# A change to a kernel

A Trainium2 kernel in raw Bass. Each change is traced through the code before it is run; then its result is given, and at the end why.

## The inputs

From the reference program:

~~~python
kernel_name = 'mk_flamingo_gated_d1_seqx_r8_4a3878'
~~~

The reference program's inputs, by name, type and shape:

~~~text
x: float32 [16, 128, 128]
ctx_1024: float32 [16, 128, 128]
g_xattn: float32 [1]
g_ffn: float32 [1]
L0_xattn_Wq: float32 [128, 128]
L0_xattn_bq: float32 [128]
L0_xattn_Wk: float32 [128, 128]
L0_xattn_bk: float32 [128]
L0_xattn_Wv: float32 [128, 128]
L0_xattn_bv: float32 [128]
L0_xattn_Wo: float32 [128, 128]
L0_xattn_bo: float32 [128]
L0_ffn_gate_w: float32 [128, 8]
L0_ffn_gate_b: float32 [8]
L0_ffn_w1: float32 [8, 128, 512]
L0_ffn_b1: float32 [8, 512]
L0_ffn_w2: float32 [8, 512, 128]
L0_ffn_b2: float32 [8, 128]
~~~

## The kernel

This version passes the check below. Parts that the changes do not touch are left out, as marked.

~~~python
import numpy as np
import concourse.bass as bass
from concourse import mybir
from contextlib import ExitStack
SEQS, QLEN, D = 16, 128, 128
HEADS, HD = 16, 8
EXPERTS, HID = 8, 512
TOKENS = SEQS * QLEN
P = 128
CHUNK = 4
CT = CHUNK * QLEN
CHUNKS = SEQS // CHUNK
# ... lines 13 to 15 left out
HALVES = 2
ROWS = 64
RING = 2
NPART = 3
VW = HD + 1
VZ = 2 * VW
HC = HID // P
CAP = TOKENS + P
TILES = TOKENS // P + EXPERTS - 1
XW = D + EXPERTS
RW = 144
SCALE_AT, SHIFT_AT, TOKEN_AT = XW, XW + 1, XW + 2
# ... lines 28 to 36 stand in the diff
LATE_PACK = (("wo", D), ("wog", EXPERTS), ("gate_w", EXPERTS), ("centre", P), ("wo_rows", D), ("bo_col", 1),
             ("expert_no", EXPERTS), ("region", EXPERTS), ("upto", EXPERTS * EXPERTS), ("tiles_no", TILES),
             ("token_no", SEQS), ("row_no", 1), ("spare", RW))
HALF_PACK = (("identb", P), ("before", P))
ROW_PACK = (("bo", D), ("bog", EXPERTS), ("gate_b", EXPERTS), ("gates", 2))
TERM_PARTS = {"q": (0, 1, 2, 0, 1, 0), "k": (0, 0, 0, 1, 1, 2)}
def build(nc, io):
# ... lines 44 to 48 left out
    with ExitStack() as ctx:
        def sb(name, shape, dt=fp32):
            return ctx.enter_context(nc.sbuf_tensor(name, shape, dt))
        def sem(name):
            return ctx.enter_context(nc.semaphore(name))
# ... lines 54 to 56 left out
        def field(pack, fields, name, width=None):
            at = 0
# ... lines 59 to 65 left out
        (_, wog, gate_w, centre, wo_rows, bo_col, expert_no, region, upto, tiles_no, token_no, row_no, spare) = (
            field("late", LATE_PACK, n) for n, _ in LATE_PACK)
        upto = upto.rearrange("p (e f) -> p e f", e=EXPERTS)
        identb, before = (field("half", HALF_PACK, n) for n, _ in HALF_PACK)
        box = field("row", ROW_PACK, "bo", XW)
        _, bog, gate_b, gate_in = (field("row", ROW_PACK, n) for n, _ in ROW_PACK)
        gates = sb("gates", [P, 2])
        junk = sb("junk", [P, 1])
        onesb = sb("onesb", [P, P], bf16)
# ... lines 75 to 77 left out
        routed = sb("routed", [P, SEQS, RW])
# ... lines 79 to 96 left out
        oT = [sb(f"oT{u}", [P, HALVES, P]) for u in range(2)]
        rsum = sb("rsum", [P, PAIRS, 2])
        heads_out = sb("heads_out", [P, PAIRS, 2, HD])
        headsT = sb("headsT", [P, P])
# ... lines 101 to 108 stand in the diff
        count_i = sb("count_i", [P, EXPERTS], i32)
        full, ends, adjust, left, behind = (sb(n, [P, EXPERTS]) for n in ("full", "ends", "adjust", "left", "behind"))
        done = sb("done", [P, EXPERTS + 1])
# ... lines 112 to 118 left out
        tab = sb("tab", [1, 2 * TILES], i32)
        R, LOADS = 6, 12
# ... lines 121 to 134 left out
        pairs = [ctx.enter_context(nc.psum_tensor(f"pair{i}", [P, 2 * CT], fp32)) for i in range(3)]
        act_bank, dve_bank = (ctx.enter_context(nc.psum_tensor(f"bank{i}", [P, CT], fp32)) for i in (6, 7))
        bank = [pair[:, k * CT:(k + 1) * CT] for pair in pairs for k in range(2)]
        bank += [act_bank[:, :], dve_bank[:, :]]
        pv_out = act_bank[:, 0:HALVES * P].rearrange("p (t q) -> p t q", t=HALVES)
        heads_turned = act_bank[:, 256:384]
        max_turned = act_bank[0:4 * PAIRS, 384:384 + P // 2].bitcast(bf16)
# ... lines 142 to 148 stand in the diff
        s_cin = [sem(f"ctx_{c}_loaded") for c in range(CHUNKS)]
        s_slots = [sem(f"other_slots_{c}_filled") for c in range(CHUNKS)]
        s_clear = {n: sem(f"{n}_stack_cleared") for n in "kq"}
# ... lines 152 to 166 left out
        s_s2, s_exp, s_pv, s_ot, s_ott = (sem(n) for n in (
            "shifted_halves_ready", "probs_halves_ready", "pv_done", "pv_evacuated", "pv_transposed"))
        s_rs, s_norm, s_ht, s_htc, s_wo, s_x1 = (sem(n) for n in (
            "sums_inverted", "heads_normalised", "heads_transposed", "headsT_ready", "output_projected", "x1_ready"))
        s_st2, s_ag2, s_veps2, s_rstd2 = (sem(n) for n in ("x1_stats_ready", "x1_moments_ready", "x1_veps_ready", "x1_rstd_ready"))
        s_shift, s_gexp, s_oh, s_rank, s_routed = (sem(n) for n in (
            "gate_logits_shifted", "gate_exp_ready", "choice_ready", "ranks_ready", "row_places_ready"))
        s_scat, s_scat_last = sem("first_rows_scattered"), sem("last_rows_scattered")
        s_base = sem("next_group_bases_ready")
# ... lines 176 to 184 left out
        class Order:
            def __init__(self, eng, s):
                self.eng, self.sem, self.n, self.at = eng, s, 0, {}
# ... lines 188 to 190 left out
            def mark(self, ins, what):
                self.n += 1
                ins.then_inc(self.sem, 1)
                self.at[what] = self.n
            def need(self, what):
                self.eng.wait_ge(self.sem, self.at[what])
# ... lines 197 to 209 left out
        ROUTE, PLACE = {9: 0, 13: 1}, {11: 0}
# ... lines 211 to 225 left out
        home = {use: k % 3 for k, use in enumerate(uses)}
        ahead = {use: uses[k - 3] if k >= 3 else ("start", k, 0) for k, use in enumerate(uses)}
        for k, s in enumerate(range(SEQS - LAG_S2, SEQS)):
            for t, last in enumerate((("score", SEQS - 1, 0), ("shifted", SEQS - LAG_S2 - 1, 1))):
                home["shifted", s, t] = home[last]
                ahead["shifted", s, t] = ("shifted", s - 1, t) if k else last
        spare_pair = home["score", SEQS - 1, 1]
# ... lines 233 to 239 stand in the diff
                return bank[{"k": (0, 3), "q": (2, 5)}[n][c]]
            return bank[2 * home[n, c, 0]]
        def turned_bank(c):
            return bank[(1, 4)[c]] if c < 2 else bank[2 * home["k", c, 0] + 1]
# ... lines 244 to 250 stand in the diff
            return bank[5 + (t - EARLY + 1) % 2][:, 0:D]
        block = ctx.enter_context(nc.Block())
        @block.sync
        def _(sp):
            def load_x(c):
                sp.dma_start(x[:, chunk(c), 0:D], io["x"][:, chunk(c), :]).then_inc(s_xin[c], 16)
            def load_ctx(c):
                sp.dma_start(ctxT[:, c * CT:(c + 1) * CT], io["ctxT"][:, c * CT:(c + 1) * CT]).then_inc(s_cin[c], 16)
            def slots(c):
                zeros = io["zeros"].to_broadcast([2 * HD, PAIRS * CT])
                for n, slot, source in (("k", 6, io["minus"]), ("k", 7, zeros), ("q", 6, zeros), ("q", 7, zeros)):
                    sp.dma_start(stack[n][slot:P:SLOTS, c].rearrange("r g t -> r (g t)"), source).then_inc(s_slots[c], 16)
            def fill(n, c, k):
                if k == 0:
                    sp.wait_ge(s_high[n], c + 1)
                elif k == 1 and c == 0:
                    sp.wait_ge(s_mid[n], 1)
                else:
                    sp.wait_ge(s_low[n], c + 1)
                for s in range(TERMS):
                    if TERM_PARTS[n][s] == k:
                        sp.dma_start(stack[n][s:P:SLOTS, c], part[n][c % RING][:, k, :]).then_inc(s_stack[n][c], 16)
# ... lines 273 to 280 left out
            sp.wait_ge(s_clear["k"], 1)
            sp.dma_start(kst[6:P:32, 0].rearrange("r g t -> r (g t)"), io["minus"][0:2 * HD:4, :]).then_inc(s_slots[0], 16)
            sp.wait_ge(s_clear["q"], 1)
# ... lines 284 to 289 left out
            def padding():
                sp.dma_start(b2g[:, :, :].rearrange("p e d -> p (e d)"), io["b2"].to_broadcast([P, EXPERTS * D])).then_inc(s_b2, 16)
                sp.wait_ge(s_late, 16)
                fronts = rows_dram[0:EXPERTS * CAP, :].rearrange("(e r) w -> r e w", r=CAP)[0:P]
                sp.dma_start(fronts, spare.unsqueeze(1).to_broadcast([P, EXPERTS, RW])).then_inc(s_spare, 16)
                sp.dma_start(rows_dram[EXPERTS * CAP:EXPERTS * CAP + P, :], spare).then_inc(s_spare, 16)
# ... lines 296 to 298 left out
            for m in range(ACT_ROWS, SEQS):
                c, u = seq_of(m)
                sp.wait_ge(s_mtc, m + 1)
                sp.dma_start(qst[6:P:32, c, :, u], nmaxT[m % 2][:, :]).then_inc(s_mrow[m % 4], 16)
                if m in later:
                    later[m]()
# ... lines 305 to 323 stand in the diff
            order = Order(pool, s_pool)
            G = nc.gpsimd
            order.after(G.memset(power[:, :], -0.5))
# ... lines 327 to 330 left out
            def powers(c):
# ... lines 332 to 336 left out
                G.tensor_tensor(std[:, chunk(c)], veps[:, chunk(c)], rstd[:, chunk(c)], ALU.mult).then_inc(s_shift1, 1)
            def normalise(c):
                wait(pool, s_xt, c - RING + 1)
                for b in range(CHUNK):
                    at = c * CHUNK + b
                    ins = G.tensor_scalar(xn[c % RING][:, b, :], x[:, at, 0:D], rstd[:, at:at + 1], shift[:, at:at + 1],
                                          ALU.mult, ALU.add)
                ins.then_inc(s_xn["pool"], 1)
# ... lines 345 to 351 left out
            def add_bias(c):
# ... lines 353 to 357 left out
                G.tensor_tensor(x[:, chunk(c), :], x[:, chunk(c), :], box.unsqueeze(1).to_broadcast([P, CHUNK, XW]), ALU.add)\
                 .then_inc(s_xb, 1)
            def powers2(g):
                pool.wait_ge(s_veps2, g + 1)
# ... lines 362 to 370 stand in the diff
                order.after(G.tensor_copy(nmax[n % 2][:, :, 0, :], smax[n % 2][:, :, :]))
                G.tensor_tensor(nmax[n % 2][:, :, 1, :], smax[n % 2][:, :, :], nmax[n % 2][:, :, 0, :], ALU.subtract)\
                 .then_inc(s_nm, 1)
            def gate_b2():
                pool.wait_ge(s_b2, 16)
                G.tensor_scalar(b2g[:, :, :].rearrange("p e d -> p (e d)"), b2g[:, :, :].rearrange("p e d -> p (e d)"),
                                gates[:, 1:2], 0.0, ALU.mult, ALU.add).then_inc(s_b2g, 1)
# ... lines 378 to 409 left out
            powers2(1)
            split_max(13)
            scatter((0, 1))
# ... lines 413 to 421 stand in the diff
            def find_tokens(t):
                if t == EARLY:
                    pool.wait_ge(s_again, 1)
# ... lines 425 to 436 left out
        def _(act):
            A = nc.scalar.activation
            act.dma_start(packs["first"][:, :], io["first"]).then_inc(s_first, 16)
# ... lines 440 to 444 left out
            act.dma_start(packs["row"][:, :], io["row"].to_broadcast([P, packs["row"].shape[1]])).then_inc(s_row, 16)
# ... lines 446 to 460 left out
            def values(c):
                act.wait_ge(s_v, c + 1)
                for r in range(2):
                    at = r * (VZ + VW)
                    ins = A(vall[:, chunk(c), :, at:at + HD].rearrange("p b j d -> p (b j) d"),
                            value_bank(c).rearrange("p (m r d) -> p m r d", r=2, d=HD)[:, :, r, :], ACT.Copy)
                ins.then_inc(s_vc, 1)
# ... lines 468 to 493 left out
            def gate_exp(g):
                act.wait_ge(s_shift, g + 1)
                A(escore[:, group(g), :], shifted[:, group(g), :], ACT.Exp).then_inc(s_gexp, 1)
# ... lines 497 to 504 left out
            def copy_heads(h, turned=heads_turned):
                wait(act, s_wo, h)
# ... lines 507 to 545 left out
            exponent(14, 0)
            act.wait_ge(s_pv, 14)
            copy_sums(13)
# ... lines 549 to 556 stand in the diff
            act.wait_ge(s_ht, 14)
            copy_heads(13, late_heads)
            act.wait_ge(s_pv, 16)
# ... lines 560 to 567 left out
            def scale_rows(t):
                act.wait_ge(s_tile[t % LOADS], 16 * (t // LOADS + 1))
                wait(act, s_tt, t - R + 1)
                A(scaled[t % R], rows[t][:, 0:D], ACT.Identity, bias=rows[t][:, SHIFT_AT:SHIFT_AT + 1],
                  scale=rows[t][:, SCALE_AT:SCALE_AT + 1]).then_inc(s_z, 1)
            def turn_rows(t):
                act.wait_ge(s_tt, t + 1)
                wait(act, s_up, t - R + 1)
                A(rowsT[t % R], bank[0][:, 0:P], ACT.Copy).then_inc(s_ttc, 1)
            def relu(t):
                act.wait_ge(s_up, t + 1)
                wait(act, s_down, t - R + 1)
                for c in range(HC if t < EARLY else HC - 1):
                    ins = A(hidT[t % R][:, c, :], bank[1 + t % 2][:, c * P:(c + 1) * P], ACT.Relu,
                            bias=w1cur[t % R][:, HID + c:HID + c + 1])
                ins.then_inc(s_ra, 1)
            act.wait_ge(s_taba, 1)
# ... lines 585 to 592 stand in the diff
                    scale_rows(t + 1)
                if t < TILES:
# ... lines 595 to 600 left out
        def _(dve):
            order = Order(dve, s_chain)
            V = nc.vector
# ... lines 604 to 610 stand in the diff
            V.memset(routed[:, :, SCALE_AT:RW], 0.0)
            def first_stats(c):
                dve.wait_ge(s_xin[c], 16)
                for b in range(c * CHUNK, (c + 1) * CHUNK):
                    ins = V.bn_stats(stats[:, b, :], x[:, b, 0:D])
                order.after(ins)
                for b in range(c * CHUNK, (c + 1) * CHUNK):
                    ins = V.bn_aggr(mv[:, b, :], stats[:, b, :])
                order.after(ins)
                V.tensor_scalar(veps[:, chunk(c)], mv[:, chunk(c), 1], EPS, None, ALU.add).then_inc(s_veps, 1)
            def take_rest(n, c):
                dve.wait_ge(s_high[n], c + 1)
                wait(dve, s_low[n], c - RING + 1)
                V.scalar_tensor_tensor(out=rest[n][c % RING][:, :], in0=front_bank(n, c), scalar=bk if n == "k" else bq,
                                       in1=part[n][c % RING][:, 0, :], op0=ALU.add, op1=ALU.subtract).then_inc(s_rest[n], 1)
            def low_part(n):
                dve.wait_ge(s_mid[n], 1)
                V.tensor_tensor(part[n][0][:, 2, :], rest[n][0][:, :], part[n][0][:, 1, :], ALU.subtract).then_inc(s_low[n], 1)
            def x_gate(c, where):
                V.tensor_tensor(x[:, chunk(c), D:XW], where.rearrange("p (t e) -> p t e", e=EXPERTS),
                                std[:, chunk(c)].unsqueeze(2).to_broadcast([P, CHUNK, EXPERTS]), ALU.mult).then_inc(s_xg, 1)
            first_stats(0)
            dve.wait_ge(s_rstd, 1)
            for b in range(CHUNK - 1):
                ins = V.tensor_scalar(xn[0][:, b, :], x[:, b, 0:D], mv[:, b, 0:1], rstd[:, b:b + 1], ALU.subtract, ALU.mult)
            ins.then_inc(s_xn["dve"], 1)
# ... lines 637 to 640 left out
            V.tensor_copy(gwc[:, :], bank[7][:, 0:EXPERTS]).then_inc(s_gwc, 1)
# ... lines 642 to 649 left out
            def first_gates():
# ... lines 651 to 653 left out
                V.tensor_copy(bog, bank[7][:, 16:24]).then_inc(s_wog, 1)
# ... lines 655 to 659 left out
            def maxima(q, t):
                if t == 0:
                    wait(dve, s_nm, q - 1)
                dve.wait_ge(s_s1, HALVES * q + t + 1)
# ... lines 664 to 666 left out
            def moments(j):
                dve.wait_ge(s_x1, j + 1)
                V.bn_stats(stats2[:, j, :], routed[:, j, 0:D]).then_inc(s_st2, 1)
            def gather_moments(j):
# ... lines 671 to 683 stand in the diff
                order.mark(V.tensor_tensor(logit[:, of, :], routed[:, of, D:XW], wide(rstd2[:, of]), ALU.mult), "logit")
# ... lines 685 to 714 stand in the diff
                order.need("apart")
                order.mark(V.scalar_tensor_tensor(out=lead[:, of], in0=escore[:, of, 1], scalar=0.0, in1=apart[:, of],
                                                  op0=ALU.is_gt, op1=ALU.mult), "lead")
# ... lines 718 to 728 stand in the diff
                V.reduce_sum(esum[:, of], escore[:, of, :], axis=AX.X)
                V.scalar_tensor_tensor(out=w_a[:, of], in0=lead[:, of], scalar=0.0, in1=escore[:, of, 1],
                                       op0=ALU.is_gt, op1=ALU.mult)
                order.mark(V.scalar_tensor_tensor(out=w_b[:, of], in0=lead[:, of], scalar=0.0, in1=escore[:, of, 0],
                                                  op0=ALU.is_le, op1=ALU.mult), "sums")
            def invert_sums(g):
                of = group(g)
                order.need("sums")
                V.reciprocal(erec[:, of], esum[:, of])
                order.mark(V.tensor_tensor(weight[:, of], w_a[:, of], w_b[:, of], ALU.add), "weight")
            def weigh_rows(g):
                of = group(g)
                order.need("weight")
                order.mark(V.tensor_tensor(weight[:, of], weight[:, of], erec[:, of], ALU.mult), "weight")
            def scale_rows(g):
                of = group(g)
                order.need("weight")
                order.mark(V.tensor_tensor(routed[:, of, SCALE_AT], weight[:, of], rstd2[:, of], ALU.mult), "scale")
            def shift_rows(g):
                of = group(g)
# ... lines 749 to 781 stand in the diff
                order.mark(V.reduce_sum(place[:, of], hit[:, of, :], axis=AX.X), "place")
            def round_places(g):
# ... lines 784 to 794 stand in the diff
                order.after(V.tensor_tensor(tab8[:, :, :], upto, of_each.unsqueeze(1).to_broadcast(E88), ALU.mult))
                order.after(V.reduce_sum(ends[:, :], tab8[:, :, :], axis=AX.X))
                order.after(V.tensor_tensor(past[:, 0:tiles, :], ends[:, :].unsqueeze(1).to_broadcast(shape),
                                            tiles_no[:, 0:tiles].unsqueeze(2).to_broadcast(shape), ALU.is_le))
                order.after(V.reduce_sum(tile_e[:, 0:tiles], past[:, 0:tiles, :], axis=AX.X))
                if tiles == LATE:
                    V.tensor_tensor(past_limit[:, :, :], past[:, :, :], limit_step[:, :].unsqueeze(1).to_broadcast(shape), ALU.mult)
                order.after(V.tensor_tensor(past[:, 0:tiles, :], past[:, 0:tiles, :],
# ... lines 803 to 810 stand in the diff
            def count_full():
                order.need("count")
                order.mark(V.tensor_copy(full[:, :], count_i[:, :]), "full")
# ... lines 814 to 839 left out
                order.mark(V.tensor_scalar(tab[:, 0:EARLY], tile_e[0:1, 0:EARLY], float(EXPERTS - 1), None, ALU.min), "tab")
            def write_starts():
# ... lines 842 to 844 left out
                V.tensor_tensor(tab[:, TILES:TILES + EARLY], tile_at[0:1, 0:EARLY], tile_r[0:1, 0:EARLY], ALU.add).then_inc(s_taba, 1)
# ... lines 846 to 851 left out
            def late_table():
                dve.wait_ge(s_base, GROUPS)
# ... lines 854 to 867 left out
                V.tensor_tensor(tab[:, TILES + EARLY:2 * TILES], tile_r[0:1, :], tile_end[0:1, :], ALU.min).then_inc(s_tabb, 1)
                order.after(V.tensor_tensor(tile_at[:, :], tile_r[:, :], tile_end[:, :], ALU.subtract))
                V.tensor_scalar(again[:, EARLY:TILES], tile_at[:, :], row_no, float(TOKENS), ALU.is_gt, ALU.mult).then_inc(s_again, 1)
            def weighted_heads(v):
                V.reciprocal(rsum[:, :, :], turned[:, :, :, HD]).then_inc(s_rs, 1)
                dve.wait_ge(s_rs, v + 1)
                wait(dve, s_ht, v)
                V.tensor_tensor(heads_out[:, :, :, :], turned[:, :, :, 0:HD],
                                rsum[:, :, :].unsqueeze(3).to_broadcast([P, PAIRS, 2, HD]), ALU.mult).then_inc(s_norm, 1)
            def add_x(h, projected=projected):
                dve.wait_ge(s_xb, h // CHUNK + 1)
                V.scalar_tensor_tensor(out=routed[:, h, 0:XW], in0=projected, scalar=gates[:, 0:1], in1=x[:, h, :],
                                       op0=ALU.mult, op1=ALU.add).then_inc(s_x1, 1)
            for n in range(SEQS):
                q, m, s, v, h = items(n)
                g0, g1, g2, g3 = (ROUTE.get(n - k) for k in range(4))
# ... lines 884 to 901 left out
                if g3 is not None:
                    sum_places(g3)
                    shift_rows(g3)
                maxima(q, 1)
                if n == 0:
                    first_gates()
# ... lines 908 to 914 stand in the diff
                    round_places(g3)
                if j >= 0 and g0 is None:
# ... lines 917 to 924 stand in the diff
                    continue
                if n in FRONT_K:
# ... lines 927 to 931 left out
                if h is not None:
                    dve.wait_ge(s_wo, h + 1)
                if n in FRONT_G:
                    dve.wait_ge(s_xgp, FRONT_G[n] - 1)
                if n in PLACE:
                    dve.wait_ge(s_rank, PLACE[n] + 1)
# ... lines 938 to 943 left out
                if g0 is not None:
                    sort_logits(g0)
                if g1 is not None:
                    take_lead(g1)
# ... lines 948 to 1011 stand in the diff
            dve.wait_ge(s_wo, 15)
            add_x(14, late_projected)
# ... lines 1014 to 1019 left out
            dve.wait_ge(s_wo, 16)
            add_x(15, late_projected)
            write_experts()
            moments(SEQS - 1)
# ... lines 1024 to 1034 stand in the diff
            def copy_w1(t, e):
                wait(dve, s_up, t - R + 1)
                wait(dve, s_ra, t - R + 1)
# ... lines 1038 to 1042 left out
            def relu(t):
# ... lines 1044 to 1046 left out
                V.tensor_scalar(hidT[t % R][:, c, :], bank[3 + t % 2][:, 0:P], w1cur[t % R][:, HID + c:HID + c + 1], 0.0,
                                ALU.add, ALU.max).then_inc(s_rv, 1)
            def add_out(t):
                dve.wait_ge(s_down, max(t + 1, EARLY - 1))
                dve.wait_ge(s_xb2, t + 1)
                V.scalar_tensor_tensor(out=result[t], in0=out_place(t), scalar=gates[:, 1:2], in1=result[t],
                                       op0=ALU.mult, op1=ALU.add).then_inc(s_res, 1)
            dve.wait_ge(s_tabb, 1)
            dve.wait_ge(s_b2g, 1)
            dve.wait_ge(s_w1, EARLY)
# ... lines 1057 to 1073 left out
        def _(pe):
            M, T = nc.tensor.matmul, nc.tensor.transpose
            def project_k(c):
                pe.wait_ge(s_cin[c], 16)
                M(front_bank("k", c), wk, ctxT[:, c * CT:(c + 1) * CT], start=True, stop=True).then_inc(s_proj["k"], 1)
            def turn_x(c):
                for t in range(CHUNK):
                    ins = T(turned_bank(c)[:, t * P:(t + 1) * P], xn[c % RING][:, t, :], ident)
                ins.then_inc(s_xt, 1)
            def project_q(c):
                pe.wait_ge(s_xtc, c + 1)
                M(front_bank("q", c), wq, xnT[c % RING][:, :], start=True, stop=True).then_inc(s_proj["q"], 1)
            def project_v(c):
                for b in range(CHUNK):
                    at = c * CHUNK + b
                    ins = M(value_bank(c)[:, b * D:(b + 1) * D], ctxT[:, at * QLEN:(at + 1) * QLEN], wv, start=True, stop=True)
                ins.then_inc(s_v, 1)
            def gate_of_x(c, where):
                for b in range(CHUNK):
                    ins = M(where[:, b * EXPERTS:(b + 1) * EXPERTS], xnT[c % RING][:, tok(b)], gate_w, start=True, stop=True)
                return ins
            def keep_warm(times, where=bank[5]):
                for k in range(times):
                    M(where, onesb[:, :], onesb[:, 0:1].to_broadcast([P, CT]), start=True, stop=True)
# ... lines 1098 to 1122 left out
            def pair_free(use):
                kind, k, t = ahead[use]
                if kind == "score":
                    pe.wait_ge(s_mx, HALVES * k + t + 1)
                elif kind == "shifted":
                    pe.wait_ge(s_exp, HALVES * k + t + 1)
# ... lines 1129 to 1143 left out
            def scores(q, t):
# ... lines 1145 to 1151 left out
                for g in range(CHUNK * t, CHUNK * (t + 1)):
                    for hp in range(2):
                        at = CT * hp + P * (g % CHUNK)
                        ins = M(out[:, at:at + P], qst[rows64(hp), c, g, u], kst[rows64(hp), c, g, u], start=True, stop=True)
                ins.then_inc(s_s1, 1)
            def shifted_scores(s, t):
                c, u = seq_of(s)
                if t == 0:
                    pe.wait_ge(s_mrow[s % 4], 16 * (s // 4 + 1))
                pair_free(("shifted", s, t))
                out = pairs[home["shifted", s, t]]
                for g in range(CHUNK * t, CHUNK * (t + 1)):
                    for hp in range(2):
# ... lines 1165 to 1176 stand in the diff
                pe.wait_ge(s_vc, v // CHUNK + 1)
                for half in range(HALVES):
                    for r in range(2):
                        for j in range(CHUNK):
                            ins = M(pv_out[32 * j:32 * j + VZ, half, :], vall[:, v, CHUNK * half + j, VZ * r:VZ * (r + 1)],
                                    probs[v % 2][:, half, r, j, :], start=r == 0, stop=r == 1)
                ins.then_inc(s_pv, 1)
# ... lines 1184 to 1186 left out
            def turn_heads(h, out=heads_turned):
                pe.wait_ge(s_norm, h + 1)
                T(out, heads_out[:, :, :, :].rearrange("p j r d -> p (j r d)"), ident).then_inc(s_ht, 1)
            def turn_sums(v):
                pe.wait_ge(s_ot, v + 1)
                for half in range(HALVES):
                    ins = T(pv_turned[:, half * P:(half + 1) * P], oT[v % 2][:, half, :], ident)
                ins.then_inc(s_ott, 1)
            def project_out(h, out=projected):
                pe.wait_ge(s_htc, h + 1)
                M(out, headsT[:, :], wox, start=True, stop=True).then_inc(s_wo, 1)
            for n in range(SEQS):
# ... lines 1199 to 1217 left out
                if n == 0:
                    pe.wait_ge(s_vc, 1)
                    project_v(1)
                    gate_of_x(1, bank[7][:, 96:128]).then_inc(s_gox, 1)
# ... lines 1222 to 1233 left out
                if v is not None or h is not None or n in FRONT_G or n in PLACE:
                    pe.wait_ge(s_vc, 2)
                    wait(pe, s_norm, n - LAG_PV)
                    wait(pe, s_x1, n - LAG_HT)
                    wait(pe, s_xg, len([k for k in FRONT_G if k < n]) + 2)
                    wait(pe, s_base, len([k for k in PLACE if k < n]))
# ... lines 1240 to 1244 left out
                    gate_of_x(FRONT_G[n], gate_x).then_inc(s_xgp, 1)
                if n in PLACE:
                    rank(PLACE[n])
# ... lines 1248 to 1266 stand in the diff
            turn_heads(12, late_heads)
            turn_sums(13)
# ... lines 1269 to 1282 stand in the diff
            pe.wait_ge(s_htc, 14)
            turn_heads(14, late_heads)
            pe.wait_ge(s_norm, 15)
            turn_sums(15)
            pe.wait_ge(s_x1, 14)
            project_out(14, late_projected)
            pe.wait_ge(s_htc, 15)
            turn_heads(15, late_heads)
            pe.wait_ge(s_x1, 15)
# ... lines 1292 to 1300 stand in the diff
                pe.wait_ge(s_z, t + 1)
                wait(pe, s_ttc, t)
                T(bank[0][:, 0:P], scaled[t % R], ident).then_inc(s_tt, 1)
            def up(t):
# ... lines 1305 to 1307 left out
                wait(pe, s_rv, t - 1 - EARLY)
                for c in range(HC):
                    out = bank[1 + t % 2][:, c * P:(c + 1) * P] if t < EARLY or c < HC - 1 else bank[3 + t % 2][:, 0:P]
                    ins = M(out, w1cur[t % R][:, c * P:(c + 1) * P], rowsT[t % R], start=True, stop=True)
                ins.then_inc(s_up, 1)
            def down(t):
# ... lines 1314 to 1316 left out
                if t >= EARLY:
                    pe.wait_ge(s_res, t - 1)
                    pe.wait_ge(s_rv, t - EARLY + 1)
                pe.wait_ge(s_ra, t + 1)
                for c in range(HC):
                    ins = M(out_place(t), hidT[t % R][:, c, :], wexp[:, ds(e, 1), c * D:(c + 1) * D].rearrange("p a d -> p (a d)"),
                            start=c == 0, stop=c == HC - 1)
                ins.then_inc(s_down, 1)
# ... lines 1325 to 1331 left out
def kernel(x, ctx_1024, g_xattn, g_ffn, L0_xattn_Wq, L0_xattn_bq, L0_xattn_Wk, L0_xattn_bk, L0_xattn_Wv, L0_xattn_bv,
# ... lines 1333 to 1347 left out
    values = {
# ... lines 1349 to 1355 left out
        "expert_no": np.tile(e.astype(f), (P, 1)), "region": np.tile((e * CAP + P).astype(f), (P, 1)),
# ... lines 1357 to 1379 left out
~~~

## The check

Each version is built for the chip and then run in the instruction-level simulator with its race detector on. The run must end, and the outputs must be finite and agree with the reference within bounds. A version can fail by a data race, a semaphore race, a deadlock, NaN or inf, wrong values, a read of memory that it has not written, or a refusal by the build. The simulator fills memory that was never written with NaN and refuses most reads of bytes that still belong to an earlier tile. The race detector takes semaphore waits and drains, with what follows from them, as order. Queue order serves between TensorE's matmuls and transposes, except in the row-tile case below; on another engine it does not order a compute instruction's write after an earlier compute instruction's read, whatever the distance. It also counts as data races, when nothing orders them, two engines on one PSUM bank and 32-partition quadrant, reads included; two matmuls from different row tiles of one tiling mode into one bank and quadrant; and two Pool instructions in which different Q7 cores both read or both write the same 16 partitions, the cores being counted from each operand's start partition. A wait on an engine's compute instruction covers its earlier compute instructions. Most reads of SBUF or PSUM bytes last written under another tensor's name are refused, padding included.

## Change 1, to the kernel above

~~~diff
--- before.py
+++ after.py
@@ -28,9 +28,12 @@
 WROW = HID + HC * D + HC
 WARM = 10
 EPS = 1e-5
-GROUP = CHUNK
-GROUPS = SEQS // GROUP
-EARLY = -(-((SEQS - GROUP) * QLEN - EXPERTS * (P - 1)) // P)
+STARTS = (0, 4, 8, 12, 16)
+GROUPS = len(STARTS) - 1
+GROUP = max(b - a for a, b in zip(STARTS, STARTS[1:]))
+FIRST = 3
+ROUTED = STARTS[FIRST]
+EARLY = -(-(ROUTED * QLEN - EXPERTS * (P - 1)) // P)
 LATE = TILES - EARLY
 FIRST_PACK = (("wk", D), ("bk", 1), ("wq", D), ("bq", 1), ("ident", P), ("bv", 1))
 VALUE_PACK = (("wv", D),)
@@ -101,8 +104,7 @@
         E3 = [P, SEQS, EXPERTS]
         logit, top, shifted, escore, hit = (sb(n, E3) for n in ("logit", "top", "shifted", "escore", "hit"))
         found = sb("found", E3, u32)
-        best2 = sb("best2", [P, SEQS, 2])
-        chosenb = [sb(f"chosenb{g}", [P, GROUP + 1, EXPERTS], bf16) for g in range(GROUPS)]
+        chosenb = [sb(f"chosenb{g}", [P, STARTS[g + 1] - STARTS[g] + 1, EXPERTS], bf16) for g in range(GROUPS)]
         apart, lead, pickno, esum, erec, w_a, w_b, weight, place = (
             sb(n, [P, SEQS]) for n in ("apart", "lead", "pickno", "esum", "erec", "w_a", "w_b", "weight", "place"))
         rowpos = sb("rowpos", [P, SEQS], u32)
@@ -142,7 +144,7 @@
         pv_turned = dve_bank[:, 0:HALVES * P]
         projected = dve_bank[:, 256:256 + XW]
         gate_x = dve_bank[:, 392:392 + CHUNK * EXPERTS]
-        ranks = dve_bank[:, 424:424 + (GROUP + 1) * EXPERTS].rearrange("p (t e) -> p t e", e=EXPERTS)
+        rank_bank = dve_bank[:, 424:424 + (GROUP + 1) * EXPERTS]
         s_first, s_wv, s_row, s_half, s_late, s_b2 = (
             sem(f"{n}_loaded") for n in ("first_pack", "value_pack", "row_pack", "half_pack", "late_pack", "b2_rows"))
         s_xin = [sem(f"x_{c}_loaded") for c in range(CHUNKS)]
@@ -233,7 +235,9 @@
         assert sorted({home["shifted", SEQS - 1, 0], home["shifted", SEQS - 1, 1], spare_pair}) == [0, 1, 2]
         late_turned, late_projected = bank[2 * spare_pair], bank[2 * spare_pair + 1][:, 0:XW]
         late_sums = bank[2 * home["shifted", SEQS - 1, 0]][:, 0:HALVES * P].rearrange("p (t q) -> p t q", t=HALVES)
-        late_ranks = bank[2 * home["shifted", SEQS - 1, 0] + 1][:, 0:(GROUP + 1) * EXPERTS].rearrange("p (t e) -> p t e", e=EXPERTS)
+        spare_ranks = bank[2 * spare_pair + 1][:, 0:(GROUP + 1) * EXPERTS]
+        def ranks_in(where, g):
+            return where[:, 0:(size(g) + 1) * EXPERTS].rearrange("p (t e) -> p t e", e=EXPERTS)
         late_heads, late_max = late_turned[:, 0:P], late_turned[0:4 * PAIRS, P:P + P // 2].bitcast(bf16)
         def front_bank(n, c):
             if c < 2:
@@ -244,7 +248,11 @@
         def value_bank(c):
             return bank[6] if c < 2 else bank[2 * home["q", c, 0] + 1]
         def group(g):
-            return slice(g * GROUP, (g + 1) * GROUP)
+            return slice(STARTS[g], STARTS[g + 1])
+        def size(g):
+            return STARTS[g + 1] - STARTS[g]
+        def group_of(t):
+            return sum(t >= at for at in STARTS[1:])
         def out_place(t):
             if t < EARLY - 1:
                 return bank[6][:, t * D:(t + 1) * D]
@@ -305,19 +313,26 @@
                 if m >= SEQS - EXPERTS:
                     e = m - (SEQS - EXPERTS)
                     sp.dma_start(wexp[:, e, :], io["wexp"][e * P:(e + 1) * P, :]).then_inc(s_wexp, 16)
-            def load_tile(t):
-                first = sp.value_load(tab[0:1, TILES + t:TILES + t + 1], min_val=0, max_val=EXPERTS * CAP)
+            def first_row(t):
+                return sp.value_load(tab[0:1, TILES + t:TILES + t + 1], min_val=0, max_val=EXPERTS * CAP)
+            def load_tile(t, first):
                 wait(sp, s_z, t - LOADS + 1)
                 sp.dma_start(rows[t], rows_dram[ds(first, P), :]).then_inc(s_tile[t % LOADS], 16)
             sp.wait_ge(s_taba, 1)
-            sp.wait_ge(s_scat, 16 * (SEQS - GROUP))
-            for t in range(EARLY):
-                load_tile(t)
+            at = [first_row(t) for t in range(2)]
+            sp.wait_ge(s_scat, 16 * ROUTED)
+            for t in range(2):
+                load_tile(t, at[t])
+            for t in range(2, EARLY):
+                load_tile(t, first_row(t))
             sp.wait_ge(s_tabb, 1)
+            at = [first_row(t) for t in range(EARLY, EARLY + 2)]
             sp.wait_ge(s_spare, 32)
-            sp.wait_ge(s_scat_last, 16 * GROUP)
-            for t in range(EARLY, TILES):
-                load_tile(t)
+            sp.wait_ge(s_scat_last, 16 * (SEQS - ROUTED))
+            for t in range(EARLY, EARLY + 2):
+                load_tile(t, at[t - EARLY])
+            for t in range(EARLY + 2, TILES):
+                load_tile(t, first_row(t))
             sp.wait_ge(s_out, 16 * TILES)
         @block.gpsimd
         def _(pool):
@@ -362,9 +377,9 @@
                 G.tensor_tensor(rstd2[:, group(g)], veps2[:, group(g)], power[:, group(g)], ALU.pow).then_inc(s_rstd2, 1)
             def scatter(seqs):
                 for t in seqs:
-                    pool.wait_ge(s_routed, t // GROUP + 1)
+                    pool.wait_ge(s_routed, group_of(t) + 1)
                     pool.indirect_dma_start(rows_dram, bass.IndirectOffsetOnAxis(ap=rowpos[:, t:t + 1], axis=0),
-                                            routed[:, t, :], None).then_inc(s_scat if t < SEQS - GROUP else s_scat_last, 16)
+                                            routed[:, t, :], None).then_inc(s_scat if t < ROUTED else s_scat_last, 16)
             def split_max(n):
                 pool.wait_ge(s_mx, HALVES * (n + 1))
                 wait(pool, s_mt, n - 1)
@@ -413,9 +428,9 @@
             split_max(14)
             scatter((2,))
             split_max(15)
-            scatter((3,))
+            scatter((3, 4))
             powers2(2)
-            scatter((4, 5, 6, 7, 8, 9, 10, 11))
+            scatter((5, 6, 7, 8, 9, 10, 11))
             powers2(3)
             scatter((12, 13, 14, 15))
             last_token = pool.to_reg(TOKENS - 1)
@@ -549,8 +564,8 @@
             act.wait_ge(s_ht, 13)
             copy_heads(12, late_heads)
             exponent(14, 1)
+            gate_exp(2)
             exponent(15, 0)
-            gate_exp(2)
             exponent(15, 1)
             act.wait_ge(s_pv, 15)
             copy_sums(14)
@@ -585,8 +600,8 @@
             act.wait_ge(s_wexp, 16 * EXPERTS)
             for t in range(EARLY):
                 copy_w1(t)
-                if t == 1:
-                    gate_exp(GROUPS - 1)
+                if FIRST + t < GROUPS:
+                    gate_exp(FIRST + t)
             scale_rows(0)
             for t in range(TILES + 1):
                 if t + 1 < TILES and t + 1 != EARLY:
@@ -604,7 +619,7 @@
             V.memset(onesb[:, :], 1.0).then_inc(s_ones, 1)
             V.memset(qst[:, 0].rearrange("p g t -> p (g t)").bitcast(fp32), 0.0).then_inc(s_clear["q"], 1)
             for g in range(GROUPS):
-                V.memset(chosenb[g][:, GROUP, :], 0.0)
+                V.memset(chosenb[g][:, size(g), :], 0.0)
             V.memset(done[:, EXPERTS:EXPERTS + 1], 0.0)
             V.memset(again[:, 0:EARLY], 0)
             V.memset(limit[:, EXPERTS:EXPERTS + 1], float(EXPERTS * CAP + P))
@@ -671,13 +686,12 @@
                 dve.wait_ge(s_st2, j + 1)
                 V.bn_aggr(mv2[:, j, :], stats2[:, j, :]).then_inc(s_ag2, 1)
             def second_veps(g):
-                dve.wait_ge(s_ag2, GROUP * (g + 1))
+                dve.wait_ge(s_ag2, STARTS[g + 1])
                 V.tensor_scalar(veps2[:, group(g)], mv2[:, group(g), 1], EPS, None, ALU.add).then_inc(s_veps2, 1)
-            GE = [P, GROUP, EXPERTS]
             def wide(a):
-                return a.unsqueeze(2).to_broadcast(GE)
-            def all_rows(a):
-                return a.unsqueeze(1).to_broadcast(GE)
+                return a.unsqueeze(2).to_broadcast([P, a.shape[1], EXPERTS])
+            def all_rows(a, g):
+                return a.unsqueeze(1).to_broadcast([P, size(g), EXPERTS])
             def scale_logits(g):
                 dve.wait_ge(s_rstd2, g + 1)
                 of = group(g)
@@ -685,30 +699,26 @@
             def bias_logits(g):
                 of = group(g)
                 order.need("logit")
-                order.mark(V.tensor_tensor(logit[:, of, :], logit[:, of, :], all_rows(gate_b), ALU.add), "logit")
+                order.mark(V.tensor_tensor(logit[:, of, :], logit[:, of, :], all_rows(gate_b, g), ALU.add), "logit")
             def sort_logits(g):
                 order.need("logit")
-                for t in range(g * GROUP, (g + 1) * GROUP):
+                for t in range(STARTS[g], STARTS[g + 1]):
                     ins = V.max(top[:, t, :], logit[:, t, :])
                 order.mark(ins, "top")
             def shift_logits(g):
                 of = group(g)
                 order.need("top")
-                V.tensor_tensor(shifted[:, of, :], top[:, of, :], top[:, of, 0:1].to_broadcast(GE), ALU.subtract)\
+                V.tensor_tensor(shifted[:, of, :], top[:, of, :], top[:, of, 0:1].to_broadcast([P, size(g), EXPERTS]), ALU.subtract)\
                  .then_inc(s_shift, 1)
             def find_experts(g):
                 order.need("top")
-                for t in range(g * GROUP, (g + 1) * GROUP):
+                for t in range(STARTS[g], STARTS[g + 1]):
                     ins = V.max_index(found[:, t, :], top[:, t, :], logit[:, t, :])
                 order.mark(ins, "found")
-            def take_best(g):
+            def how_far_apart(g):
                 of = group(g)
                 order.need("found")
-                order.mark(V.tensor_copy(best2[:, of, :], found[:, of, 0:2]), "best")
-            def how_far_apart(g):
-                of = group(g)
-                order.need("best")
-                order.mark(V.tensor_tensor(apart[:, of], best2[:, of, 1], best2[:, of, 0], ALU.subtract), "apart")
+                order.mark(V.tensor_tensor(apart[:, of], found[:, of, 1], found[:, of, 0], ALU.subtract), "apart")
             def take_lead(g):
                 of = group(g)
                 dve.wait_ge(s_gexp, g + 1)
@@ -718,11 +728,11 @@
             def pick_later(g):
                 of = group(g)
                 order.need("lead")
-                order.mark(V.scalar_tensor_tensor(out=pickno[:, of], in0=lead[:, of], scalar=0.0, in1=best2[:, of, 0],
+                order.mark(V.scalar_tensor_tensor(out=pickno[:, of], in0=lead[:, of], scalar=0.0, in1=found[:, of, 0],
                                                   op0=ALU.max, op1=ALU.add), "pick")
             def mark_choice(g):
                 order.need("pick")
-                V.tensor_tensor(chosenb[g][:, 0:GROUP, :], all_rows(expert_no), wide(pickno[:, group(g)]), ALU.is_equal)\
+                V.tensor_tensor(chosenb[g][:, 0:size(g), :], all_rows(expert_no, g), wide(pickno[:, group(g)]), ALU.is_equal)\
                  .then_inc(s_oh, 1)
             def sum_scores(g):
                 of = group(g)
@@ -749,33 +759,16 @@
                 order.need("scale")
                 V.scalar_tensor_tensor(out=routed[:, of, SHIFT_AT], in0=mv2[:, of, 0], scalar=-1.0, in1=routed[:, of, SCALE_AT],
                                        op0=ALU.mult, op1=ALU.mult)
-            def choose(g):
-                scale_logits(g)
-                bias_logits(g)
-                sort_logits(g)
-                shift_logits(g)
-                find_experts(g)
-                take_best(g)
-                how_far_apart(g)
-            def weigh(g):
-                take_lead(g)
-                pick_later(g)
-                mark_choice(g)
-                sum_scores(g)
-                invert_sums(g)
-                weigh_rows(g)
-                scale_rows(g)
-                shift_rows(g)
             def base(g):
                 return region if g == 0 else bases[:, g, :] if g < GROUPS else limit[:, 0:EXPERTS]
-            def add_bases(g, ranks=ranks):
-                of = group(g)
-                order.mark(V.tensor_tensor(hit[:, of, :], ranks[:, 0:GROUP, :], all_rows(base(g)), ALU.add), "hit")
-                V.tensor_tensor(base(g + 1), ranks[:, GROUP, :], base(g), ALU.add).then_inc(s_base, 1)
+            def add_bases(g, where=rank_bank):
+                of, ranks = group(g), ranks_in(where, g)
+                order.mark(V.tensor_tensor(hit[:, of, :], ranks[:, 0:size(g), :], all_rows(base(g), g), ALU.add), "hit")
+                V.tensor_tensor(base(g + 1), ranks[:, size(g), :], base(g), ALU.add).then_inc(s_base, 1)
             def keep_chosen(g):
                 of = group(g)
                 order.need("hit")
-                order.mark(V.tensor_tensor(hit[:, of, :], hit[:, of, :], chosenb[g][:, 0:GROUP, :], ALU.mult), "hit")
+                order.mark(V.tensor_tensor(hit[:, of, :], hit[:, of, :], chosenb[g][:, 0:size(g), :], ALU.mult), "hit")
             def sum_places(g):
                 of = group(g)
                 order.need("hit")
@@ -784,11 +777,6 @@
                 of = group(g)
                 order.need("place")
                 V.tensor_copy(rowpos[:, of], place[:, of]).then_inc(s_routed, 1)
-            def to_places(g):
-                add_bases(g)
-                keep_chosen(g)
-                sum_places(g)
-                round_places(g)
             E88 = [P, EXPERTS, EXPERTS]
             def past_ends(tiles, of_each):
                 shape = [P, tiles, EXPERTS]
@@ -803,8 +791,8 @@
                                             adjust[:, :].unsqueeze(1).to_broadcast(shape), ALU.mult))
                 order.after(V.reduce_sum(tile_r[:, 0:tiles], past[:, 0:tiles, :], axis=AX.X))
             def count_rows():
-                dve.wait_ge(s_base, GROUPS - 1)
-                order.mark(V.tensor_tensor(count_i[:, :], base(GROUPS - 1), region, ALU.subtract), "count")
+                dve.wait_ge(s_base, FIRST)
+                order.mark(V.tensor_tensor(count_i[:, :], base(FIRST), region, ALU.subtract), "count")
             def count_tiles():
                 order.need("count")
                 order.mark(V.tensor_scalar(count_i[:, :], count_i[:, :], 7, None, ALU.arith_shift_right), "count")
@@ -908,7 +896,7 @@
                 if g0 is not None:
                     scale_logits(g0)
                 if g1 is not None:
-                    take_best(g1)
+                    how_far_apart(g1)
                 if g2 is not None:
                     sum_scores(g2)
                 if g3 is not None:
@@ -917,8 +905,6 @@
                     gather_moments(j)
                 if g0 is not None:
                     bias_logits(g0)
-                if g1 is not None:
-                    how_far_apart(g1)
                 if g2 is not None:
                     invert_sums(g2)
                 if n == SEQS - 1:
@@ -948,64 +934,63 @@
                 if g2 is not None:
                     add_bases(g2)
                     weigh_rows(g2)
+            weigh_rows(1)
             dve.wait_ge(s_ott, 12)
+            weighted_heads(11)
+            scale_rows(1)
+            dve.wait_ge(s_rank, 2)
+            add_bases(1, spare_ranks)
+            shift_rows(1)
             dve.wait_ge(s_wo, 11)
-            weighted_heads(11)
             add_x(10)
-            weigh_rows(1)
+            keep_chosen(1)
             moments(10)
+            sum_places(1)
             gather_moments(10)
-            dve.wait_ge(s_rank, 2)
-            add_bases(1)
-            scale_rows(1)
+            round_places(1)
             dve.wait_ge(s_wo, 12)
             add_x(11, late_projected)
-            keep_chosen(1)
-            shift_rows(1)
             moments(11)
-            sum_places(1)
             gather_moments(11)
-            round_places(1)
             second_veps(2)
             dve.wait_ge(s_ott, 13)
             weighted_heads(12)
+            scale_logits(2)
+            bias_logits(2)
+            sort_logits(2)
+            shift_logits(2)
+            find_experts(2)
+            dve.wait_ge(s_wo, 13)
+            add_x(12, late_projected)
+            how_far_apart(2)
             dve.wait_ge(s_ott, 14)
             weighted_heads(13)
-            scale_logits(2)
-            dve.wait_ge(s_wo, 13)
-            add_x(12, late_projected)
-            bias_logits(2)
+            take_lead(2)
             moments(12)
-            sort_logits(2)
+            pick_later(2)
             gather_moments(12)
-            shift_logits(2)
-            find_experts(2)
-            take_best(2)
-            how_far_apart(2)
-            take_lead(2)
-            pick_later(2)
             mark_choice(2)
             sum_scores(2)
+            invert_sums(2)
+            weigh_rows(2)
             dve.wait_ge(s_rank, 3)
-            add_bases(2, late_ranks)
-            invert_sums(2)
+            add_bases(2)
+            scale_rows(2)
             keep_chosen(2)
-            weigh_rows(2)
             sum_places(2)
-            scale_rows(2)
             shift_rows(2)
+            count_rows()
             round_places(2)
             dve.wait_ge(s_ott, 15)
             weighted_heads(14)
-            count_rows()
+            count_tiles()
             dve.wait_ge(s_wo, 14)
             add_x(13, late_projected)
-            count_tiles()
+            count_full()
             moments(13)
-            count_full()
-            gather_moments(13)
             adjust_starts()
             spread_full()
+            gather_moments(13)
             dve.wait_ge(s_ott, 16)
             weighted_heads(15)
             sum_ends()
@@ -1024,11 +1009,26 @@
             write_starts()
             gather_moments(SEQS - 1)
             second_veps(GROUPS - 1)
-            choose(GROUPS - 1)
+            scale_logits(3)
+            bias_logits(3)
+            sort_logits(3)
+            shift_logits(3)
+            find_experts(3)
+            how_far_apart(3)
             early_done()
-            weigh(GROUPS - 1)
-            dve.wait_ge(s_rank, GROUPS)
-            to_places(GROUPS - 1)
+            take_lead(3)
+            pick_later(3)
+            mark_choice(3)
+            sum_scores(3)
+            invert_sums(3)
+            weigh_rows(3)
+            scale_rows(3)
+            shift_rows(3)
+            dve.wait_ge(s_rank, 4)
+            add_bases(3)
+            keep_chosen(3)
+            sum_places(3)
+            round_places(3)
             late_table()
             def expert_of(t):
                 return dve.value_load(tab[0:1, t:t + 1], min_val=0, max_val=EXPERTS - 1)
@@ -1165,12 +1165,13 @@
                         at = CT * hp + P * (g % CHUNK)
                         ins = M(out[:, at:at + P], kst[rows64(hp), c, g, u], qst[rows64(hp), c, g, u], start=True, stop=True)
                 ins.then_inc(s_s2, 1)
-            def rank(g, ranks=ranks):
+            def rank(g, where=rank_bank):
                 pe.wait_ge(s_oh, g + 1)
+                ranks, last = ranks_in(where, g), size(g)
                 M(ranks, before, chosenb[g][:, :, :], start=True, stop=False)
-                for b in range(GROUP):
-                    ins = M(ranks[:, b + 1:, :], onesb[:, :], chosenb[g][:, b:b + 1, :].to_broadcast([P, GROUP - b, EXPERTS]),
-                            start=False, stop=b == GROUP - 1)
+                for b in range(last):
+                    ins = M(ranks[:, b + 1:, :], onesb[:, :], chosenb[g][:, b:b + 1, :].to_broadcast([P, last - b, EXPERTS]),
+                            start=False, stop=b == last - 1)
                 ins.then_inc(s_rank, 1)
             def weigh_values(v, pv_out=pv_out):
                 pe.wait_ge(s_exp, HALVES * (v + 1))
@@ -1248,19 +1249,19 @@
             shifted_scores(13, 0)
             shifted_scores(13, 1)
             pe.wait_ge(s_mx, HALVES * SEQS)
+            rank(1, spare_ranks)
             turn_max(15, late_max)
             turn_heads(11, late_heads)
             pe.wait_ge(s_ot, 12)
             pe.wait_ge(s_mtc, 15)
             pe.wait_ge(s_htc, 11)
             weigh_values(12)
-            pe.wait_ge(s_norm, 12)
-            pe.wait_ge(s_x1, 11)
-            rank(1)
+            pe.wait_ge(s_base, 2)
             project_out(11, late_projected)
             shifted_scores(14, 0)
             shifted_scores(14, 1)
-            pe.wait_ge(s_base, 2)
+            pe.wait_ge(s_norm, 12)
+            pe.wait_ge(s_x1, 11)
             turn_sums(12)
             weigh_values(13)
             pe.wait_ge(s_mtc, 16)
@@ -1269,14 +1270,14 @@
             pe.wait_ge(s_x1, 12)
             project_out(12, late_projected)
             shifted_scores(15, 0)
+            shifted_scores(15, 1)
             turn_heads(13, late_heads)
-            shifted_scores(15, 1)
+            rank(2)
             pe.wait_ge(s_ot, 14)
             weigh_values(14)
-            pe.wait_ge(s_exp, HALVES * 15 + 1)
-            rank(2, late_ranks)
             weigh_values(15, late_sums)
             pe.wait_ge(s_norm, 14)
+            pe.wait_ge(s_base, 3)
             turn_sums(14)
             pe.wait_ge(s_x1, 13)
             project_out(13, late_projected)
@@ -1292,9 +1293,9 @@
             project_out(15, late_projected)
             pe.wait_ge(s_ot, 16)
             pe.wait_ge(s_veps2, GROUPS)
-            keep_warm(12, bank[2 * home["shifted", SEQS - 1, 0]])
+            keep_warm(6, bank[2 * home["shifted", SEQS - 1, 0]])
             pe.wait_ge(s_x1, SEQS)
-            rank(GROUPS - 1)
+            rank(3)
             keep_warm(2, bank[2 * home["shifted", SEQS - 1, 0]])
             pe.wait_ge(s_wexp, 16 * EXPERTS)
             def turn_rows(t):
~~~

### Trace

1. Hunks in order.
- Constants: `STARTS = (0, 4, 8, 12, 16)` gives GROUPS 4, GROUP 4, FIRST 3, ROUTED 12.
- Tiles: `best2` is removed and `chosenb` is sized per group.
- PSUM: `rank_bank` is bank 7, columns 424:464. `spare_ranks` is bank `2*spare_pair+1`, columns 0:40.
- SP: row numbers of two tiles are loaded ahead of the scatter waits.
- Pool: scatter 4 moves before `powers2(2)`.
- ACT: `gate_exp(2)` precedes `exponent(15, 0)`, and `gate_exp(3)` falls at t=0.
- DVE: `found` (u32) is read directly, and the tail order and waits change.
- PE: `rank(1)` goes to the spare bank before `turn_max(15)`, `rank(2)` goes to bank 7, the s_norm, s_x1 and s_base waits move, and keep_warm shrinks.

2. Constants. EARLY = ceil((12*128 - 8*127)/128) = ceil(520/128) = 5, the old value. `group_of(4)` = 1, so scatter 4 waits for s_routed 2; `group_of(12)` = 3 waits for 4. The s_scat target is 16*12 and the last one 16*4, as before. A rank output has (4+1)*8 = 40 columns, and 424+40 = 464 is below 512.

3. Operands. `how_far_apart` subtracts two u32 slices into fp32. The Trainium skill's VectorE page says integer operands are converted and compute is fp32, so indices 0..7 and a negative difference are exact. `pick_later` mixes fp32 `lead` with u32 `found`. `order.need("found")` precedes the subtraction, and "lead" follows "apart", so each read follows a wait. `best2` has no reader in the printed lines.

4. SP. Both early `first_row` calls follow `s_taba`, and both late ones follow `s_tabb`. `load_tile` still follows the scatter waits. The late list covers tiles 5, 6, then 7..22. Only two held values are live at a time.

5. `rank(1, spare_ranks)`. It needs `s_oh` 2. Group 1 enters at n=13, so its choice is marked in the loop, in a left-out line. DVE does not need this rank before the loop ends. `pe.wait_ge(s_mx, HALVES * SEQS)` covers the last reads of the spare pair. DVE waits `s_rank` 2 and reads it in `add_bases(1, spare_ranks)`. `project_out(11, late_projected)` writes the same bank only after `pe.wait_ge(s_base, 2)`, whose increment comes after both reads. This is ordered. Meanwhile `turn_max(15)` and `turn_heads(11)` write the pair's other bank.

6. `rank(2)` in bank 7. It stands after `turn_heads(13)`, which waits `s_norm` 14, so `weighted_heads(13)` has finished with bank 7. DVE reads after `s_rank` 3, and `turn_sums(14)` follows `pe.wait_ge(s_base, 3)`. Ordered.

7. Is there a cycle through `s_oh` 3? mark_choice(2) needs `s_gexp` 3. ACT reaches `gate_exp(2)` after `exponent(14, 1)`, needing `s_pv` 14 and `s_ht` 13. PE supplies these after `s_norm` 12, `s_x1` 11 and `s_norm` 13, all incremented by DVE before `take_lead(2)`. Pool's `powers2(2)` needs `s_routed` 2 and `s_veps2` 3, both earlier. `add_x(12)` needs `s_wo` 13, which needs `s_x1` 12, from `add_x(11)`. `weighted_heads(13)` needs turn_sums(13), which precedes rank(2). No cycle. `gate_exp(3)` at t=0 waits for shift_logits(3), which depends on nothing that ACT does after `copy_w1(0)` in the printed lines.

8. The removed guard before `weighted_heads(11)`. Before, the DVE ran `wait_ge(s_ott, 12)`, `wait_ge(s_wo, 11)`, `weighted_heads(11)`, `add_x(10)`. Now it runs `dve.wait_ge(s_ott, 12)`, `weighted_heads(11)`, later `dve.wait_ge(s_wo, 11)`, `add_x(10)`. `weighted_heads` reads `turned`, filled from `pv_turned = dve_bank[:, 0:HALVES * P]`, which is bank 7. `add_x(10)` uses its default `projected = dve_bank[:, 256:256 + XW]`, also bank 7, so `project_out(10)` writes bank 7 in all four quadrants. Can that matmul run while the DVE reads the transposed sums?

9. Which comes first on PE at n=15, turn_sums(11) or project_out(10)? The calls are in left-out lines 1240 to 1244. The waits ahead of them stand as `s_norm`, `s_x1`, `s_xg`, `s_base`, the readers of turn_sums, project_out, gate_of_x and rank in that order. The last two calls are printed in exactly that order. The tail issues turn_sums(13) before project_out(12), turn_sums(14) before project_out(13), and turn_sums(15) before project_out(14). The loop's DVE side takes `s_wo`, `s_xgp` and `s_rank` waits for the bank too. All this points to turn_sums(11) first, though the call lines themselves are unseen.

10. With that order, `s_ott` 12 says nothing of project_out(10). Other waits reaching the DVE: `weighted_heads` has `wait(dve, s_ht, v)`, that is turn_heads(10), whose copy project_out(10) needs, so it is earlier. `s_s1` 32 from maxima(15, 1) covers scores(15, 1). The bank-7 block ends the loop body, so those scores appear to be issued before it. `s_rank` 2 would cover project_out(10), but the DVE waits for it after `weighted_heads(11)`. Nothing orders the two. project_out(10) also does not wait for `s_norm` 12; its loop wait is only `wait(pe, s_norm, 11)`. So a TensorE write and VectorE reads meet in bank 7. The Trainium skill's PSUM page states that disjoint columns of one bank and quadrant still collide.

11. Other removed waits. `s_norm` 12 and `s_x1` 11 now follow project_out(11), which is in the spare bank, and stand before turn_sums(12) writes bank 7. Closed. The `s_exp` 31 wait went with rank(2)'s old bank; `weigh_values(15, late_sums)` waits `s_exp` 32 itself. `count_rows` waits `s_base` 3 before reading bases. rank(3) follows `s_x1` 16, and DVE had finished weighted_heads(15) before that add.

12. Weighing. Values, build and progress look sound. The one gap is `weighted_heads(11)` ahead of `s_wo` 11, an unordered same-bank access with project_out(10). It is a fault on the inferred PE order; a reversed order in the unseen lines would close it. The forecast is a data race by PSUM bank conflict.

Verdict before the run: it fails with a data race (chance of passing: 27 in 100).

### Result

The version failed with a data race.

~~~text
PsumBankConflict: PSUM bank conflict (core 0): DVE READ(bank7) and the earlier PE WRITE(bank7) both use PSUM bank 7, partitions 0-31, and nothing orders them: the earlier instruction is PE instruction #803 and engine DVE is only synchronized with PE instructions through #802.
Prior Instruction I-3976 :  PE Matmult wait:S[headsT_ready]>=11 out=[dt.float32@bank7_set+256:[[512, 128], [1, 136]]] in=[dt.float32@late_pack_set:[[665, 128], [1, 136]], dt.float32@headsT_set:[[128, 128], [1, 128]]] start_tensor_calc=True stop_tensor_calc=True tile_size=(128, 128) tile_position=(0, 0)  update:S[output_projected]++1
Current Instruction I-1918 : DVE Reciprocal wait:S[pv_transposed]>=12 out=[dt.float32@rsum_set:[[16, 128], [1, 16]]] in=[dt.float32@bank7_set+8:[[512, 128], [32, 8], [9, 2]]]  update:S[sums_inverted]++1
~~~

## Trying a fix

Steps 8 to 10 found this. PE #803 is `project_out(10)`, the write at `bank7_set+256` that raises `output_projected`; the DVE Reciprocal of `weighted_heads(11)` waits only `pv_transposed` 12, so DVE knows PE through #802. `dve.wait_ge(s_wo, 11)` must again precede it.

~~~diff
--- before.py
+++ after.py
@@ -937,4 +937,5 @@
             weigh_rows(1)
             dve.wait_ge(s_ott, 12)
+            dve.wait_ge(s_wo, 11)
             weighted_heads(11)
             scale_rows(1)
@@ -942,5 +943,4 @@
             add_bases(1, spare_ranks)
             shift_rows(1)
-            dve.wait_ge(s_wo, 11)
             add_x(10)
             keep_chosen(1)
~~~

The count 11 covers PE #803 before the Reciprocal, and `add_x(10)` stays behind it. The wait adds no cycle: the original DVE order held it there, and `project_out(10)` precedes `rank(1, spare_ranks)` on PE. The later `weighted_heads` calls are clear, since projections 11 to 15 use the spare bank and `rank(2)` follows `s_norm` 14. The remaining risk is a fault in the reordered tail that this one hid. Chance of passing: 87 in 100.

The patched version passed the check.

The run confirms that the moved wait cures the fault in the simulator; the patched version was not run on a chip. No hunk was tested alone. The patch takes back one line: `weighted_heads(11)` and `scale_rows(1)` can no longer overlap `project_out(10)`. The calls `add_bases(1, spare_ranks)` and `shift_rows(1)` could not overlap it before either, since they follow `dve.wait_ge(s_rank, 2)` and `rank(1, spare_ranks)` comes after that projection on PE. Guarding that projection on PE by `s_norm` 12 would also order the two, but its call is in left-out lines and this was not tried.

## Why change 1 failed

The deciding rule is in the check and on the Trainium skill's PSUM page: two engines must not touch one bank and 32-partition quadrant at once, and disjoint columns do not help. Before the change, the `s_wo` wait in front of `weighted_heads(11)` kept the two apart.

A chip is exposed too. By the PSUM page such an overlap raises `PSUM_COLLISION` and colliding reads return wrong data. Whether the two overlap in a given execution was not tried.

The trace in hindsight. The forecast was right, and by the real cause. Steps 8 and 10 decided it, and they hold. Step 9 rested on left-out lines: it inferred from the order of the waits and the tail that `turn_sums(11)` comes before `project_out(10)`. The message bears this out, since the `pv_transposed` wait covers PE only up to the instruction before the projection. Step 8's link from `turned` to bank 7 was also unprinted, and the operand of the Reciprocal confirms it. The patched version keeps the rest of the change and passed, so the check found nothing against the closings in steps 3 to 7 and 11.

To carry over. When a wait is moved down to the instruction that consumes its data, check whether it also kept another engine's write out of a PSUM bank and quadrant that the instructions between read, even at other columns.
